# A change to a kernel

A Trainium2 kernel in raw Bass. Each change is traced through the code before it is run; then its result is given, and at the end why.

## The inputs

From the reference program:

~~~python
kernel_name = 'mk_adaln_d1_jaxref_r4_8f7cc7'
_drawn_inputs = setup_inputs
def setup_inputs(seed: int=0):
    np.random.seed(seed)
    _w = jnp.asarray
    def _L0_attn_setup():
        import jax, jax.numpy as jnp
        import numpy as np
        import math
        DIM = 256
        H = 16
        DK = DIM // H
        SEG = 128
        NN = 2
        DIL = 4
        B, L = (2, 2048)
        def _attn(q, k, v):
            scores = jnp.einsum('bshqd,bshkd->bshqk', q, k) / math.sqrt(q.shape[-1])
            a = jax.nn.softmax(scores, axis=-1)
            return jnp.einsum('bshqk,bshkd->bshqd', a, v)
        key = jax.random.key(seed)
        ks = jax.random.split(key, 9)
        scale = 1.0 / math.sqrt(DIM)
        def lin(k):
            return jax.random.normal(k, (DIM, DIM), jnp.float32) * scale
        return {'x': jax.random.normal(ks[0], (B, L, DIM), jnp.float32), 'Wq': lin(ks[1]), 'bq': jnp.zeros((DIM,), jnp.float32), 'Wk': lin(ks[2]), 'bk': jnp.zeros((DIM,), jnp.float32), 'Wv': lin(ks[3]), 'bv': jnp.zeros((DIM,), jnp.float32), 'Wo': lin(ks[4]), 'bo': jnp.zeros((DIM,), jnp.float32)}
    _L0_attn_in = _L0_attn_setup()
    def _L0_ffn_setup():
        import jax, jax.numpy as jnp
        import numpy as np
        B, N, D, E, R, K = (4, 512, 256, 8, 64, 2)
        key = jax.random.key(seed)
        ks = jax.random.split(key, 5)
        scale = 0.02
        return {'x': jax.random.normal(ks[0], (B, N, D), dtype=jnp.float32), 'gate_w': jax.random.normal(ks[1], (D, E), dtype=jnp.float32) * scale, 'Wu': jax.random.normal(ks[2], (E, D, R), dtype=jnp.float32) * scale, 'Wv': jax.random.normal(ks[3], (E, D, R), dtype=jnp.float32) * scale, 'Wo': jax.random.normal(ks[4], (E, R, D), dtype=jnp.float32) * scale}
    _L0_ffn_in = _L0_ffn_setup()
    _L0_c = _w((lambda *s: np.random.randn(*s).astype(np.float32) * 0.05)(8, 256))
    _L0_wmod = _w((lambda *s: np.random.randn(*s).astype(np.float32) * 0.05)(256, 6 * 256) * 256 ** (-0.5))
    _d = {'L0_attn_x': _L0_attn_in['x'], 'L0_attn_Wq': _L0_attn_in['Wq'], 'L0_attn_bq': _L0_attn_in['bq'], 'L0_attn_Wk': _L0_attn_in['Wk'], 'L0_attn_bk': _L0_attn_in['bk'], 'L0_attn_Wv': _L0_attn_in['Wv'], 'L0_attn_bv': _L0_attn_in['bv'], 'L0_attn_Wo': _L0_attn_in['Wo'], 'L0_attn_bo': _L0_attn_in['bo'], 'L0_ffn_gate_w': _L0_ffn_in['gate_w'], 'L0_ffn_Wu': _L0_ffn_in['Wu'], 'L0_ffn_Wv': _L0_ffn_in['Wv'], 'L0_ffn_Wo': _L0_ffn_in['Wo'], 'L0_c': _L0_c, 'L0_wmod': _L0_wmod}
    _x0 = _d['L0_attn_x']
    _d['L0_attn_x'] = jax.random.normal(jax.random.fold_in(jax.random.key(seed), 1), (8, 2048, 256), dtype=_x0.dtype)
    del _x0
    return _d
def setup_inputs(seed=0):
    import zlib
    import numpy as np
    out = dict(_drawn_inputs(seed))
    spreads = {'L0_attn_bq': (0.0, 0.8),
     'L0_attn_bk': (0.0, 0.8),
     'L0_attn_bv': (0.0, 0.1),
     'L0_attn_bo': (0.0, 0.332)}
    factors = {'L0_ffn_gate_w': 8.0, 'L0_ffn_Wu': 8.0, 'L0_ffn_Wv': 8.0, 'L0_ffn_Wo': 8.0}
    for name, (base, spread) in spreads.items():
        noise = np.random.default_rng([zlib.crc32(name.encode()), seed]).standard_normal(out[name].shape)
        drawn = base * np.exp(spread * noise) if base else spread * noise
        out[name] = jnp.asarray(drawn.astype(out[name].dtype))
    for name, factor in factors.items():
        out[name] = (out[name] * factor).astype(out[name].dtype)
    return out
~~~

## The kernel

This version passes the check below. Parts that the changes do not touch are left out, as marked.

~~~python
from contextlib import ExitStack
import concourse.bass as bass
from concourse import mybir
ALU = mybir.AluOpType
ACT = mybir.ActivationFunctionType
AX_X = mybir.AxisListType.X
F32 = mybir.dt.float32
F32R = mybir.dt.float32r
BF16 = mybir.dt.bfloat16
U32 = mybir.dt.uint32
P = 128
DIM = 256
CH = DIM // P
HEADS = 16
DK = DIM // HEADS
HP = HEADS // CH
DIL = 4
ND = P // DIL
NG = 5
NEXP, RANK = 8, 64
ER = NEXP * RANK
EPS = 1e-5
PLACES = 2 * 8 + 2
OWN = NG - 1
STACK = 6 * DK
ROWS = STACK + 2 * NG
Q_PARTS = [0, 0, 1, 0, 2, 1]
K_PARTS = [0, 1, 0, 2, 0, 1]
VW = DK + 1
HC = 32
OW = 4 * VW + HC
RING = 4
PROBS = 4
MOD_LOADS = 3
QKV_LOADS = 8
CONST_LOADS = 24
SILU_READY = 3
QKV_READY = 8
MODS_READY = 10
WEIGHTS_READY = 14
SETUP_V = 31
SETUP_A = 6
ONEHOT_READY = 6
KD_CLEAR = 10
BLOCKS_CLEAR = 11
SETUP_P = 13
def view(ap, dims):
    return bass.AP(ap.tensor, ap.offset, [ap.ap[0]] + [list(d) for d in dims])
def wait(eng, sem, value):
    if not (isinstance(value, int) and value <= 0):
        eng.wait_ge(sem, value)
def wait_apart(eng, sem, value, passed):
    if not (isinstance(value, int) and value <= 0):
        eng.wait_ge(sem, value)
        eng.sem_inc(passed, 1)
def adaln_block(nc, x, wq, bq, wk, bk, wv, bv, wo, bo, gate_w, w_up, w_gate, w_down, c, wmod, out):
    batches, length, _ = x.shape
    segs = length // P
    pairs = batches * segs // 2
    seq_pairs = segs // 2
    seq_shift = seq_pairs.bit_length() - 1
    assert seq_pairs == 1 << seq_shift and pairs % RING == 0 and 2 * RING == 8
    x_pairs = x.rearrange("b (s i p) d -> (b s) p i d", i=2, p=P)
    out_pairs = out.rearrange("b (s i p) d -> (b s) p i d", i=2, p=P)
    ctx = ExitStack()
    with ctx:
        def sb(name, shape, dt=F32):
            return ctx.enter_context(nc.sbuf_tensor(name, shape, dt))
        def sem(name):
            return ctx.enter_context(nc.semaphore(name))
        vseg_words = ND * HEADS * VW
        v_scr = nc.dram_tensor("v_scr", [batches * (segs + 4), ND, HEADS * VW], F32, kind="Internal").ap()
        g_scr = nc.dram_tensor("g_scr", [batches, 3 * DIM], F32, kind="Internal").ap()
# ... lines 74 to 84 left out
        sT_c = sb("sT_c", [P, CH, batches])
        QS = sb("QS", [P, RING, HP, CH, 2 * P], BF16)
        KS = sb("KS", [P, RING, HP, CH, 2 * P], BF16)
        KD = sb("KD", [P, HP * CH, PLACES, ND], BF16)
# ... lines 89 to 144 left out
        ps_m = [ctx.enter_context(nc.psum_tensor(f"ps_m{n}", [P, 512], F32)) for n in range(2)]
        ps_s = [ctx.enter_context(nc.psum_tensor(f"ps_s{n}", [P, 512], F32)) for n in range(2)]
        ps_o = [ctx.enter_context(nc.psum_tensor(f"ps_o{n}", [P, 512], F32)) for n in range(2)]
        ps_d = [ctx.enter_context(nc.psum_tensor(f"ps_d{n}", [P, 512], F32)) for n in range(2)]
# ... lines 149 to 155 left out
        setup_v = sem("setup_v")
        setup_p = sem("setup_p")
# ... lines 158 to 183 left out
        rs1_done = sem("rs1_done")
        h_full = sem("h_full")
        h_evac = sem("h_evac")
        h_split = sem("h_split")
        qk_evac = sem("qk_evac")
        qk_high = sem("qk_high")
        qk_split = sem("qk_split")
        v_evac = sem("v_evac")
        kd_done = sem("kd_done")
# ... lines 193 to 231 left out
        def on(pair):
            return not isinstance(pair, int) or 0 <= pair < pairs
        def done(pair):
            return min(max(pair + 1, 0), pairs) if isinstance(pair, int) else pair + 1
        def rows_of(t, pair):
            if isinstance(pair, int):
                return t[pair]
            return t[bass.ds(pair, 1)].rearrange("a p i d -> (a p) i d")
        def run_steps(eng, step):
            for p in range(-4, pairs + 2):
                step(p, p % RING)
        def seq_of(pair):
            return pair >> seq_shift
        def v_slot(pair):
            return (pair + 2 * seq_of(pair)) * 2 + 2
        @block.sync
        def _(sp):
            loads = 0
            def const_load(dst, src, loaded=const_in):
                sp.dma_start(dst, src).then_inc(loaded, 16)
                return 1
            def staged(at, n):
                return stage[:, at:at + n]
            wmod_by_rows = wmod.rearrange("(k p) n -> p k n", p=P)
# ... lines 256 to 280 left out
            for j in range(HP):
                for k in range(CH):
                    row = (2 * j + k) % HP * DK
                    loads += const_load(stage_o[row:row + DK, (j // 4) * DIM:(j // 4 + 1) * DIM],
                                        wo[(k * HP + j) * DK:(k * HP + j + 1) * DK, :])
            loads += const_load(bo8[:, :], bass.AP(bo.tensor, 0, [[0, batches], [1, DIM]]))
            loads += const_load(gatew[:, :, :], gate_w.rearrange("(k p) e -> p k e", p=P))
            assert loads == CONST_LOADS
            sp.wait_ge(setup_p, BLOCKS_CLEAR)
            for e in (0, segs + 2):
                sp.dma_start(bass.AP(v_scr.tensor, e * vseg_words,
                                     [[HEADS * VW, 2 * ND], [(segs + 4) * vseg_words, batches], [1, HEADS * VW]]),
                             view(v_blk[0:2 * ND, 0, 0, 0, 0:1], [(0, batches), (1, HEADS * VW)])
                             ).then_inc(pads_out, 16)
            def maxima(pair, u, i):
                wait_apart(sp, mT_evac, 2 * pair + i + 1, settled)
                wait_apart(sp, m_in[i], 32 * pair, settled)
                for a in range(2):
                    row = STACK + a * NG
                    sp.dma_start(QS[row:row + NG, u, :, :, i * P:(i + 1) * P].rearrange("g j k q -> g (j k) q"),
                                 mT[0:NG * HEADS, a, :]).then_inc(m_in[i], 16)
            def stacks(pair, u, n):
                if pair == 1 and n == 0:
                    sp.wait_ge(setup_v, WEIGHTS_READY)
                if pair == 2 and n == 0:
                    sp.wait_ge(setup_v, SETUP_V)
                wait_apart(sp, qk_split, 2 * pair + n + 1, settled)
                wait_apart(sp, ss_done, 16 * (pair - RING + 1), settled)
                wait_apart(sp, stack_in[n], 96 * pair, settled)
                dst = (QS, KS)[n]
                for blk, part in enumerate((Q_PARTS, K_PARTS)[n]):
                    sp.dma_start(dst[blk * DK:(blk + 1) * DK, u, :, :, :].rearrange("c j k t -> c j (k t)"),
                                 parts[:, n, part, :]).then_inc(stack_in[n], 16)
            def load_x(p, u):
                wait_apart(sp, x_loaded, 16 * p, settled)
                wait_apart(sp, xT_done, p - 1, settled)
                sp.dma_start(x_in[:, u % 2, :, :], rows_of(x_pairs, p)).then_inc(x_loaded, 16)
            def step(p, u):
                if RING <= p < pairs - RING:
                    load_x(p + 4, u)
                if p == 1:
                    sp.wait_ge(gates_out, 16)
                if p == -1:
                    sp.wait_ge(pads_out, 32)
                if on(p - 1):
                    wait_apart(sp, res_loaded, 32 * (p - 1), settled)
                    wait_apart(sp, stored, 16 * (p - 2), settled)
                    sp.dma_start(x_res[:, (u + 1) % 2, :, :], rows_of(x_pairs, p - 1)).then_inc(res_loaded, 16)
                    sp.dma_start(gates[:, (u + 1) % 2, :],
                                 bass.AP(g_scr.tensor, seq_of(p - 1) * (3 * DIM), [[0, P], [1, 3 * DIM]])
                                 ).then_inc(res_loaded, 16)
                if on(p):
                    wait_apart(sp, v_out, 16 * done(p + 1), settled)
                    wait_apart(sp, vblk_done, 2 * p, settled)
                    load_near_v(1, v_slot(p) + 1)
                if on(p + 1):
                    wait_apart(sp, v_out, 16 * done(p + 2), settled)
                    wait_apart(sp, vblk_done, 2 * p + 1, settled)
                    load_near_v(0, v_slot(p + 1))
                if on(p):
                    maxima(p, u, 1)
                a = (u + 3) % RING
                if on(p + 3):
                    for n in range(2):
                        stacks(p + 3, a, n)
                        if n == 0 and isinstance(p, int) and p < RING - 1 and on(p + 5):
                            load_x(p + 5, u + 1)
                if on(p + 1):
                    maxima(p + 1, (u + 1) % RING, 0)
                if on(p - 2):
                    wait_apart(sp, res_done, p - 1, settled)
                    sp.dma_start(rows_of(out_pairs, p - 2), x_res[:, u % 2, :, :]).then_inc(stored, 16)
                if on(p + 3):
                    wait_apart(sp, v_out, 16 * (p + 3), settled)
                    wait_apart(sp, v_evac, p + 4, settled)
                    at = v_slot(p + 3)
                    sp.dma_start(
                        bass.AP(v_scr.tensor, at * vseg_words, [[HEADS * VW, ND], [vseg_words, 2], [1, HEADS * VW]]),
                        v_own[0:P:DIL, a, :, :, :].rearrange("p i h w -> p i (h w)")).then_inc(v_out, 16)
                if p == -1:
                    sp.dma_start(g_scr, gates8[:, :]).then_inc(gates_out, 16)
            def neighbours(slot):
                return bass.AP(v_scr.tensor, (slot - 2) * vseg_words,
                               [[3 * vseg_words, 2], [HEADS * VW, ND], [1, HEADS * VW]])
            def load_near_v(i, slot):
                for half in range(2):
                    sp.dma_start(v_dil[half * 2 * ND:(half + 1) * 2 * ND, i, :],
                                 neighbours(slot + half)).then_inc(vdil_in[i], 16)
            run_steps(sp, step)
            sp.wait_ge(stored, 16 * pairs)
            sp.wait_ge(v_out, 16 * pairs)
            for n in range(2):
                sp.wait_ge(m_in[n], 32 * pairs)
                sp.wait_ge(stack_in[n], 96 * pairs)
        @block.tensor
        def _(pe):
            def split_mm(dst, stat, mov, first, last):
                (s_hi, s_lo), (m_hi, m_lo) = stat, mov
                nc.tensor.matmul(dst, s_hi, m_hi, start=first, stop=False)
                nc.tensor.matmul(dst, s_hi, m_lo, start=False, stop=False)
                return nc.tensor.matmul(dst, s_lo, m_hi, start=False, stop=last)
            def w(at, n):
                return w_hi[:, at:at + n], w_lo[:, at:at + n]
            mods = stage[:, 5120:8192].rearrange("p (k n) -> p k n", k=CH)
            def modulations(first):
                for n, m in ((0, 1), (1, 0)) if first else ((2, 4), (3, 3)):
                    for k in range(CH):
                        at = (n * CH + k) * batches
                        for kk in range(CH):
                            col = m * DIM + k * P
                            mm = nc.tensor.matmul(ps_m[0][:, at:at + batches], mods[:, kk, col:col + P],
                                                  sT_c[:, kk, :], start=(kk == 0), stop=(kk == CH - 1))
                mm.then_inc(setup_t, 1)
            def gate_rows():
                for n, m in enumerate((2, 5)):
                    for kk in range(CH):
                        mm = nc.tensor.matmul(ps_m[1][0:batches, n * DIM:(n + 1) * DIM], sT_c[:, kk, :],
                                              mods[:, kk, m * DIM:(m + 1) * DIM],
                                              start=(kk == 0), stop=(kk == CH - 1))
                mm.then_inc(setup_t, 1)
            pe.wait_ge(setup_a, 2)
            pe.wait_ge(mods_in, 16 * MOD_LOADS)
            modulations(True)
            pe.wait_ge(setup_p, KD_CLEAR)
            def bank_left(p, last, *before):
                wait(pe, *last)
                if not 2 * RING <= p < pairs - 2 * RING:
                    for use in before:
                        wait(pe, *use)
            def x_transposed(p, u):
                pe.wait_ge(ln1_done, p + 1)
                bank_left(p, (s2_done, 2 * done(p - 5)), (qk_evac, 2 * done(p - 1)))
                for k in range(CH):
                    for i in range(2):
                        mm = nc.tensor.transpose(ps_d[0][:, (2 * k + i) * P:(2 * k + i + 1) * P],
                                                 x_in[:, u % 2, i, k * P:(k + 1) * P], ident[:, :])
                mm.then_inc(xT_done, 1)
# ... lines 418 to 437 left out
            def experts_transposed(p, i):
                pe.wait_ge(s3_done, 2 * p + i + 1)
                if i == 0:
                    pe.wait_ge(s1_done, 2 * p + 2)
                else:
                    pe.wait_ge(sT_split, 2 * p + 1)
                for e in range(4):
                    mm = nc.tensor.transpose(ps_d[1][:, e * P:(e + 1) * P], s_act[:, i, e * P:(e + 1) * P],
                                             ident[:, :])
                mm.then_inc(sT_done, 1)
            def project(p, n):
                pe.wait_ge(h_split, p + 1)
                if p == 0 and n == 0:
                    pe.wait_ge(setup_v, QKV_READY)
                if n == 1:
                    bank_left(p, (mT_evac, 2 * done(p - 3)), (qk_evac, 2 * p + 1))
# ... lines 454 to 485 left out
            def g_transposed(p):
                pe.wait_ge(ln2_done, p + 1)
                pe.wait_ge(mT_evac, min(2 * p + 5, 2 * pairs) if isinstance(p, int) else 2 * p + 5)
                for k in range(CH):
                    for i in range(2):
# ... lines 491 to 493 left out
            def gate_logits(p):
                pe.wait_ge(g_evac, p + 1)
                for i in range(2):
                    for kk in range(CH):
                        mm = nc.tensor.matmul(lgts[:, i * NEXP:(i + 1) * NEXP], g32[:, kk, i * P:(i + 1) * P],
                                              gatew[:, kk, :], start=(kk == 0), stop=(kk == CH - 1))
                mm.then_inc(lg_done, 1)
            def experts_up(p, i, n):
# ... lines 502 to 504 left out
                elif n == 0:
                    bank_left(p, (y_done, done(p - 1)), (oT_split, p + 1))
                else:
                    pe.wait_ge(lg_read, p + 1)
                for kk in range(CH):
                    mm = split_mm(ps_d[1 - n][:, :],
                                  (g_hi[:, kk, i * P:(i + 1) * P], g_lo[:, kk, i * P:(i + 1) * P]),
                                  w(2048 + 1024 * n + 512 * kk, ER), kk == 0, kk == CH - 1)
                mm.then_inc(uv_done, 1)
            def near_keys(rows, j, k, r):
                return KD[0:rows, 2 * j + k, 2 * r:2 * r + 4, :].rearrange("p s n -> p (s n)")
            def scores_for_max(p, u, t):
                i, j = divmod(t, HP)
                if t == 0 and p == 0:
                    pe.wait_ge(setup_v, SETUP_V)
                if t == 0:
                    pe.wait_ge(stack_in[0], 96 * (p + 1))
                    pe.wait_ge(stack_in[1], 96 * (p + 1))
                    pe.wait_ge(kd_done, min(2 * p + 3, 2 * pairs) if isinstance(p, int) else 2 * p + 3)
                if t == HP:
                    pe.wait_ge(kd_done, 2 * done(p + 1))
                wait(pe, max_done, 16 * p + t - 1)
                bank = ps_m[t % 2]
                own = slice(i * P, (i + 1) * P)
                for k in range(CH):
                    q = QS[0:STACK, u, j, k, own]
                    nc.tensor.matmul(bank[:, 2 * k * P:(2 * k + 1) * P], q, KS[0:STACK, u, j, k, own],
                                     start=True, stop=True)
                    mm = nc.tensor.matmul(bank[:, (2 * k + 1) * P:(2 * k + 2) * P], q,
                                          near_keys(STACK, j, k, 2 * u + i), start=True, stop=True)
                mm.then_inc(sm_done, 1)
            def scores_for_exp(p, u, t):
                i, j = divmod(t, HP)
                if t == 0 and p == 0:
                    pe.wait_ge(setup_a, SETUP_A)
                    pe.wait_ge(const_in, 16 * CONST_LOADS)
                if j == 0:
                    pe.wait_ge(m_in[i], 32 * (p + 1))
                wait(pe, exp_done, 16 * p + t - 1)
                bank = ps_s[t % 2]
                own = slice(i * P, (i + 1) * P)
                for k in range(CH):
                    q = QS[0:ROWS, u, j, k, own]
                    nc.tensor.matmul(bank[:, 2 * k * P:(2 * k + 1) * P], KS[0:ROWS, u, j, k, own], q,
                                     start=True, stop=True)
                    mm = nc.tensor.matmul(bank[:, (2 * k + 1) * P:(2 * k + 2) * P],
                                          near_keys(ROWS, j, k, 2 * u + i), q, start=True, stop=True)
                mm.then_inc(ss_done, 1)
            def probs_times_v(p, u, t):
# ... lines 554 to 563 left out
                for k in range(CH):
# ... lines 565 to 569 left out
                    if n == 7:
                        mm = nc.tensor.matmul(bank[:, at + 4 * VW:at + NG * VW], pr[:, 0, :],
                                              v_own[:, u, i, k * HP + j, :], start=True, stop=True)
                if t % 2 and n < 7:
                    for h in range(4):
                        half, k = divmod(h, CH)
                        v = v_own[:, u, i, k * HP + j - 1 + half, 0:1]
                        mm = nc.tensor.matmul(bank[h * HC:(h + 1) * HC, 512 - P:512], view(v, [(1, HC)]),
                                              probs[:, (t - 1 + half) % PROBS, k, 0, :], start=True, stop=True)
                mm.then_inc(av_done, 1)
            def own_transposed(p, n):
                pe.wait_ge(own_evac, 7 * p + n + 1)
                nc.tensor.transpose(view(ps_o[n % 2][:, 4 * VW:4 * VW + 1], [(OW, 4), (1, HC)]),
                                    own_sb[:, n % 2, :], ident[:, :]).then_inc(own_back, 1)
            def step(p, u):
                for t in range(16):
                    if t in (0, 2) and on(p - 2):
                        experts_transposed(p - 2, t // 2)
                    if t == 1 and on(p + 3):
                        x_transposed(p + 3, (u + 3) % RING)
                    if t == 2 and p == -2:
                        pe.wait_ge(const_in, 16 * CONST_LOADS)
                        modulations(False)
                        gate_rows()
                    if t == 4 and on(p + 3):
                        project_v(p + 3)
                    if t == 4 and on(p):
                        maxima_transposed(p, 1)
                    if t == 5 and on(p - 1):
                        o_transposed(p - 1)
                    if t == 5 and on(p + 3):
                        project(p + 3, 1)
                    if t == 7 and on(p - 1):
                        project_out(p - 1)
                    if t in (8, 9) and on(p - 2):
                        down(p - 2, t - 8)
                    if t == 10 and on(p - 1):
                        g_transposed(p - 1)
                    if t >= 12 and on(p - 1):
                        experts_up(p - 1, (t - 12) // 2, t % 2)
                    if on(p):
                        scores_for_exp(p, u, t)
                    if on(p + 1):
                        scores_for_max(p + 1, (u + 1) % RING, t)
                    if t == 9 and on(p + 1):
                        maxima_transposed(p + 1, 0)
                    if t >= 2 and on(p):
                        probs_times_v(p, u, t - 2)
                    if t < 2 and on(p - 1):
                        probs_times_v(p - 1, (u + 3) % RING, t + 14)
                    if t == 0 and on(p - 1):
                        own_transposed(p - 1, 6)
                    if t >= 4 and t % 2 == 0 and on(p):
                        own_transposed(p, (t - 4) // 2)
                    if t == 3 and on(p + 3):
                        project(p + 3, 0)
                    if t == 11 and on(p - 1):
                        gate_logits(p - 1)
            run_steps(pe, step)
        @block.scalar
        def _(act):
            act.wait_ge(mods_in, 16 * MOD_LOADS)
            nc.scalar.activation(sT_c[:, :, :], cT[:, :, :], ACT.Tanh, scale=0.5).then_inc(setup_a, 1)
            act.wait_ge(setup_v, SILU_READY)
            nc.scalar.activation(sT_c[:, :, :], sT_c[:, :, :], ACT.Copy, scale=0.5).then_inc(setup_a, 1)
            def near_rows(near):
                nc.scalar.activation(KD[STACK:P, :, near:PLACES:4, :],
                                     view(v_ring[STACK:P, 0, 2 * HEADS * VW:2 * HEADS * VW + 1],
                                          [(0, HEADS), (0, (PLACES - near + 3) // 4), (0, ND)]),
                                     ACT.Identity, bias=onehot[STACK:P, near:near + 1]).then_inc(setup_a, 1)
            act.wait_ge(setup_p, KD_CLEAR)
            for near in range(2):
                near_rows(near)
            act.wait_ge(setup_v, MODS_READY)
            def mod(n, k, pair):
                return modT[:, bass.ds((n * CH + k) * batches + seq_of(pair), 1)]
# ... lines 646 to 672 left out
            def exps(p, t):
                act.wait_ge(ss_done, 16 * p + t + 1)
                wait(act, av_done, 16 * p + t - PROBS + (1 if t % 2 else 2))
                nc.scalar.activation(probs[:, t % PROBS, :, :, :].rearrange("p k n q -> p (k n q)"),
                                     ps_s[t % 2][:, :], ACT.Exp).then_inc(exp_done, 1)
            def own_copy(p, n):
                act.wait_ge(av_done, 16 * p + 2 * n + 2)
                wait(act, own_back, 7 * p + n - 1)
                nc.scalar.activation(own_sb[:, n % 2, :], ps_o[n % 2][:, 512 - P:512],
                                     ACT.Copy).then_inc(own_evac, 1)
            def max_evac(p, i):
                act.wait_ge(mT_done, 2 * p + i + 1)
                wait(act, m_in[1 - i], 32 * (p + i))
                nc.scalar.activation(mT[0:NG * HEADS, :, :].rearrange("p a q -> p (a q)"),
                                     maxT.bitcast(BF16), ACT.Copy).then_inc(mT_evac, 1)
            def qk_copy(p, n):
                act.wait_ge(qkv_done, 3 * p + 2 * n + 1)
                wait(act, qk_split, 2 * (p - 1) + n + 1)
                for k in range(CH):
                    ins = nc.scalar.activation(qk32[:, n, k, :], ps_d[0][:, k * 2 * P:(k + 1) * 2 * P], ACT.Identity,
                                               scale=(0.25, 1.0)[n], bias=bqk[:, n, k:k + 1])
                ins.then_inc(qk_evac, 1)
            def high_copy(p, n):
                act.wait_ge(qk_evac, 2 * p + n + 1)
                wait(act, stack_in[n], 96 * p)
                nc.scalar.activation(parts[:, n, 0, :], qk32[:, n, :, :].rearrange("p k t -> p (k t)"),
                                     ACT.Copy).then_inc(qk_high, 1)
            def s_copy(p, i):
                act.wait_ge(sT_done, 2 * p + i + 1)
                wait(act, down_done, p)
                nc.scalar.activation(sT_hi[:, i, :, :].rearrange("p e t -> p (e t)"), ps_d[1][:, :],
                                     ACT.Copy).then_inc(sT_evac, 1)
            def tanh_u(p, i):
                act.wait_ge(uv_done, 4 * p + 2 * i + 1)
                wait(act, s1_done, 2 * p + i)
                nc.scalar.activation(th[:, :], ps_d[1][:, :], ACT.Tanh, scale=0.5).then_inc(th_done, 1)
            def step(p, u):
                for t in range(16):
                    if t == 0 and on(p - 1):
                        own_copy(p - 1, 6)
                    if t >= 4 and t % 2 == 0 and on(p):
                        own_copy(p, (t - 4) // 2)
                    if t == 4 and on(p):
                        max_evac(p, 1)
                    if t == 4 and on(p + 3):
                        high_copy(p + 3, 0)
                    if t == 15 and p == -3:
                        for near in range(2, 4):
                            near_rows(near)
                    if t in (0, 2) and on(p - 2):
                        s_copy(p - 2, t // 2)
                    if t == 1 and on(p + 3):
                        act.wait_ge(xT_done, p + 4)
                        wait(act, qkv_done, 3 * (p + 3))
                        modulated(p + 3, 0, h32, h_hi, h_full).then_inc(h_evac, 1)
                    if t == 5 and on(p - 1):
                        act.wait_ge(oT_done, p)
                        wait(act, attn_done, p - 1)
                        nc.scalar.activation(oT_hi[:, :, :].rearrange("p k t -> p (k t)"), ps_d[1][:, :],
                                             ACT.Copy).then_inc(oT_evac, 1)
                    if t == 5 and on(p + 3):
                        qk_copy(p + 3, 1)
                    if t == 9 and on(p + 1):
                        max_evac(p + 1, 0)
                    if t == 10 and on(p - 1):
                        act.wait_ge(gT_done, p)
                        wait(act, uv_done, 4 * (p - 1))
                        modulated(p - 1, 2, g32, g_hi, g_full).then_inc(g_evac, 1)
                    if t in (12, 14) and on(p - 1):
                        tanh_u(p - 1, (t - 12) // 2)
                    if t == 13 and on(p - 1):
                        act.wait_ge(dlt_done, p)
                        nc.scalar.activation(ed[:, :], dlt[:, :], ACT.Exp).then_inc(ed_done, 1)
                    if on(p):
                        exps(p, t)
                    if t == 3 and on(p + 3):
                        qk_copy(p + 3, 0)
                    if t == 7 and on(p + 2):
                        if isinstance(p, int) and p == -2:
                            near_copy(0, 0, 0)
                        near_copy(p + 2, (u + 2) % RING, 1)
                    if t == 6 and on(p + 3):
                        high_copy(p + 3, 1)
                    if t == 6 and on(p):
                        v_blocks(p, 1)
                    if t == 11 and on(p + 1):
                        v_blocks(p + 1, 0)
                    if t == 14 and on(p + 3) and not (isinstance(p, int) and p == -3):
                        near_copy(p + 3, (u + 3) % RING, 0)
            run_steps(act, step)
        @block.vector
        def _(dve):
            setup = [0]
            def setup_inc(ins):
                ins.then_inc(setup_v, 1)
                setup[0] += 1
                dve.wait_ge(setup_v, setup[0])
            setup_inc(nc.vector.memset(v_own[:, :, :, :, DK:VW], 1.0))
            setup_inc(nc.vector.memset(v_ring[:, :, 2 * HEADS * VW:2 * HEADS * VW + 16], 0.0))
# ... lines 772 to 777 left out
            def ordered(w):
                return w[:, 0:2 * CH * DIM].rearrange("p (b c j) -> p b c j", c=DK, j=HP)
            def low(at, raw):
                n = raw.shape[-1]
                return nc.vector.tensor_tensor(w_lo[:, at:at + n], raw, w_hi[:, at:at + n].bitcast(F32), ALU.subtract)
            def qkv_weights():
                dve.wait_ge(qkv_in, 16 * QKV_LOADS)
                setup_inc(nc.vector.tensor_copy(ordered(w_hi), by_channel))
                setup_inc(nc.vector.tensor_tensor(ordered(w_lo), by_channel, ordered(w_hi).bitcast(F32),
                                                  ALU.subtract))
                setup_inc(nc.vector.tensor_copy(w_hi[:, values], stage[:, values]))
                setup_inc(low(2 * CH * DIM, stage[:, values]))
                setup_inc(nc.vector.tensor_scalar(bqk[:, 0, :], bqk[:, 0, :], 0.25, None, ALU.mult))
                assert setup[0] == QKV_READY
            def modulations(first):
                half = CH * batches
                for n in range(2) if first else range(2, 4):
                    setup_inc(nc.vector.tensor_scalar(modT[:, n * half:(n + 1) * half],
                                                      ps_m[0][:, n * half:(n + 1) * half],
                                                      1.0 if n % 2 == 0 else 0.0, None, ALU.add))
            def other_weights():
                dve.wait_ge(const_in, 16 * CONST_LOADS)
                rest = slice(2048, 5120)
                setup_inc(nc.vector.tensor_copy(w_hi[:, 1536:2048], stage_o))
                setup_inc(nc.vector.tensor_copy(w_hi[:, rest], stage[:, rest]))
                setup_inc(low(1536, stage_o))
                setup_inc(low(2048, stage[:, rest]))
                assert setup[0] == WEIGHTS_READY
            def gate_rows():
                raw = gates8[:, 0:2 * DIM]
                setup_inc(nc.vector.tensor_copy(raw, ps_m[1][0:batches, :]))
                setup_inc(nc.vector.tensor_scalar(gtmp[:, 0, :], raw, 0.25, None, ALU.max))
                setup_inc(nc.vector.scalar_tensor_tensor(out=gtmp[:, 0, :], in0=raw, scalar=0.0, in1=gtmp[:, 0, :],
                                                         op0=ALU.is_ge, op1=ALU.mult))
                setup_inc(nc.vector.tensor_scalar(gtmp[:, 1, :], raw, -0.25, None, ALU.min))
                setup_inc(nc.vector.scalar_tensor_tensor(out=gtmp[:, 1, :], in0=raw, scalar=0.0, in1=gtmp[:, 1, :],
                                                         op0=ALU.is_lt, op1=ALU.mult))
                setup_inc(nc.vector.tensor_tensor(raw, gtmp[:, 0, :], gtmp[:, 1, :], ALU.add))
                setup_inc(nc.vector.tensor_tensor(gates8[:, 2 * DIM:3 * DIM], gates8[:, 0:DIM], bo8[:, :], ALU.mult))
            def own_rows():
                dve.wait_ge(setup_p, SETUP_P)
                for u in range(RING):
                    rows = KS[STACK:P, u, :, :, :].rearrange("p j k t -> p (j k t)")
                    setup_inc(nc.vector.tensor_scalar(rows, rows, onehot[STACK:P, OWN:NG], None, ALU.add))
            def block_sums():
                dve.wait_ge(pads_out, 32)
                for g in range(4):
                    setup_inc(nc.vector.memset(v_blk[g * ND:(g + 1) * ND, :, :, g, DK:VW], 4.0))
            def layer_norm_stats(src, st, mv, ve, free_sem, free_val, own, at, done):
                for i in range(2):
                    nc.vector.bn_stats(st[:, i, :], src(i)).then_inc(own, 1)
                wait_apart(dve, own, at + 2, settled)
                for i in range(2):
                    nc.vector.bn_aggr(mv[:, i, :], st[:, i, :]).then_inc(own, 1)
                dve.wait_ge(own, at + 4)
                wait(dve, free_sem, free_val)
                nc.vector.tensor_scalar(ve[:, :], mv[:, :, 1], EPS, None, ALU.add).then_inc(done, 1)
            def norm1_stats(p, u):
                dve.wait_ge(x_loaded, 16 * (p + 1))
                layer_norm_stats(lambda i: x_in[:, u % 2, i, :], st1, mv1, ve1, rs1_done, p, own_ln1, 4 * p, ln1_var)
            def norm1(p, u):
                dve.wait_ge(rs1_done, p + 1)
                for i in range(2):
                    ins = nc.vector.tensor_scalar(x_in[:, u % 2, i, :], x_in[:, u % 2, i, :], mv1[:, i, 0:1],
                                                  rs1[:, i:i + 1], ALU.subtract, ALU.mult)
                ins.then_inc(ln1_done, 1)
# ... lines 844 to 867 left out
            def normalise(p, n):
                if n < 7:
                    dve.wait_ge(own_back, 7 * p + n + 1)
                else:
                    dve.wait_ge(av_done, 16 * p + 2 * n + 2)
                i, jj = divmod(n, 4)
                if jj == 0:
                    wait(dve, osum_done, 2 * p + i)
                bank = ps_o[n % 2]
                r = rsum[:, n % 2, :]
                nc.vector.reciprocal(r.rearrange("p (h g) -> p h g", h=4),
                                     view(bank[:, DK:DK + 1], [(OW, 4), (VW, NG)])).then_inc(own_nm, 1)
                dve.wait_ge(own_nm, 8 * p + n + 1)
                nc.vector.tensor_tensor(o_grp[:, 4 * jj:4 * jj + 4, :, :],
                                        view(bank[:, 0:1], [(OW, 4), (VW, NG), (1, DK)]),
                                        view(r, [(NG, 4), (1, NG), (0, DK)]), ALU.mult).then_inc(norm_done, 1)
# ... lines 884 to 900 left out
            def norm2_stats(p, u):
                dve.wait_ge(x1_done, p + 1)
                layer_norm_stats(lambda i: x_res[:, u % 2, i, :], st2, mv2, ve2, rs2_done, p, own_ln2, 4 * p, ln2_var)
# ... lines 904 to 953 left out
            def low_part(dst, full, high, done):
                nc.vector.tensor_tensor(dst, full, high.bitcast(F32), ALU.subtract).then_inc(done, 1)
            def flat(t):
                return t.rearrange("p k t -> p (k t)")
            def s_low(p, i):
                dve.wait_ge(sT_evac, 2 * p + i + 1)
                low_part(flat(sT_lo[:, i, :, :]), ps_d[1][:, :], flat(sT_hi[:, i, :, :]), sT_split)
            def step(p, u):
                for t in range(16):
                    if t == 15 and p == -3:
                        other_weights()
                    if t == 15 and p == -2:
                        dve.wait_ge(setup_t, 3)
                        modulations(False)
                        gate_rows()
                        own_rows()
                        block_sums()
                        assert setup[0] == SETUP_V
                    if t == 4 and p == 0:
                        dve.wait_ge(gates_out, 16)
                    if t == 0 and on(p - 2):
                        gated_v(p - 2, 1)
                    if t == 0 and on(p):
                        max_parts(p, 1)
                    if t in (0, 2) and on(p - 2):
                        s_low(p - 2, t // 2)
                    if t == 1 and on(p - 1):
# ... lines 981 to 1008 left out
                    if t == 4 and on(p + 3):
                        v_copy(p + 3, (u + 3) % RING)
                    if t >= 5 and t % 2 and on(p):
                        normalise(p, (t - 5) // 2)
                    if on(p + 1):
                        maxima(p + 1, t)
                    if t == 1 and on(p - 1):
                        normalise(p - 1, 7)
            norm1_stats(0, 0)
            norm1(0, 0)
            qkv_weights()
            dve.wait_ge(setup_t, 1)
            modulations(True)
            assert setup[0] == MODS_READY
            run_steps(dve, step)
        @block.gpsimd
        def _(pool):
            nc.gpsimd.memset(onehot[:, :], 0.0).then_inc(setup_p, 1)
            nc.gpsimd.memset(ident[:, :], 0.0).then_inc(setup_p, 1)
            nc.gpsimd.memset(identb[:, :], 0.0).then_inc(setup_p, 1)
            nc.gpsimd.memset(neg_half[:, :], -0.5).then_inc(setup_p, 1)
            pool.wait_ge(setup_p, 4)
            count = 4
            for a in range(2):
                nc.gpsimd.affine_select(out=onehot[STACK:P, :], in_=onehot[STACK:P, :], compare_op=ALU.not_equal,
                                        fill=1.0, base=-a * NG, pattern=[[-1, NG]],
                                        channel_multiplier=1).then_inc(setup_p, 1)
                count += 1
                pool.wait_ge(setup_p, count)
            assert count == ONEHOT_READY
            for m in (ident, identb):
                nc.gpsimd.affine_select(out=m[:, :], in_=m[:, :], compare_op=ALU.not_equal, fill=1.0, base=0,
                                        pattern=[[-1, P]], channel_multiplier=1).then_inc(setup_p, 1)
            nc.gpsimd.iota(iota8[:, :], pattern=[[1, NEXP]], base=0, channel_multiplier=0,
                           allow_small_or_imprecise_dtypes=True).then_inc(setup_p, 1)
            nc.gpsimd.memset(view(KD[0:STACK, 0, 0, 0:2].bitcast(F32), [(PLACES * ND // 2, HEADS), (1, 3 * ND // 2)]),
                             0.0).then_inc(setup_p, 1)
            nc.gpsimd.memset(v_blk[:, :, :, :, :], 0.0).then_inc(setup_p, 1)
            def clear_own_rows(first):
                nc.gpsimd.memset(view(KS[STACK:P, first, 0, 0, 0:2].bitcast(F32), [(1, 4096)]),
                                 0.0).then_inc(setup_p, 1)
            pool.wait_ge(setup_p, BLOCKS_CLEAR)
            def qk_parts(p, n):
                pool.wait_ge(qk_high, 2 * p + n + 1)
                x32 = qk32[:, n, :, :].rearrange("p k t -> p (k t)")
                high, mid, low = (parts[:, n, s, :] for s in range(3))
                at = 2 * (2 * p + n)
                nc.gpsimd.tensor_tensor(x32, x32, high, ALU.subtract).then_inc(own_qk, 1)
                wait_apart(pool, own_qk, at + 1, settled)
                nc.gpsimd.tensor_scalar(mid, x32, 1.0, 0.0, ALU.mult, ALU.add).then_inc(own_qk, 1)
                pool.wait_ge(own_qk, at + 2)
                nc.gpsimd.tensor_tensor(low, x32, mid, ALU.subtract).then_inc(qk_split, 1)
            def sum_groups(p, i):
                pool.wait_ge(norm_done, 8 * p + 4 * i + 4)
                wait(pool, oT_done, p)
                at = 2 * (2 * p + i)
                o = o_grp
                nc.gpsimd.tensor_tensor(o[:, :, 0:2, :], o[:, :, 0:2, :], o[:, :, 2:4, :],
                                        ALU.add).then_inc(own_os, 1)
                pool.wait_ge(own_os, at + 1)
                nc.gpsimd.tensor_tensor(o_sum[:, i, :, :], o[:, :, 0, :], o[:, :, 1, :],
                                        ALU.add).then_inc(own_os, 1)
                pool.wait_ge(own_os, at + 2)
                nc.gpsimd.tensor_tensor(o_sum[:, i, :, :], o_sum[:, i, :, :], o[:, :, 4, :],
                                        ALU.add).then_inc(osum_done, 1)
            def flat(t):
                return t[:, :, :].rearrange("p k t -> p (k t)")
            def expert_weight(p, i):
                pool.wait_ge(s2_done, 2 * p + i + 1)
                pool.wait_ge(w_done, p + 1)
                nc.gpsimd.tensor_tensor(s_act[:, i, :].rearrange("p (e r) -> p e r", e=NEXP),
                                        s_act[:, i, :].rearrange("p (e r) -> p e r", e=NEXP),
                                        view(wexp[:, i, 0:1], [(1, NEXP), (0, RANK)]),
                                        ALU.mult).then_inc(s3_done, 1)
            def last_sum(p, u):
                pool.wait_ge(y_done, p + 1)
                nc.gpsimd.tensor_tensor(x_res[:, u % 2, :, :], x_res[:, u % 2, :, :], y32[:, :, :],
                                        ALU.add).then_inc(res_done, 1)
            def inv_std(ve, rs, var, p, done):
                pool.wait_ge(var, p + 1)
                nc.gpsimd.tensor_tensor(rs[:, :], ve[:, :], neg_half[:, :], ALU.pow).then_inc(done, 1)
            def step(p, u):
                for t in range(16):
                    if t == 0 and on(p - 2):
                        expert_weight(p - 2, 1)
                    if t == 1 and on(p + 3):
                        pool.wait_ge(h_evac, p + 4)
                        wait(pool, qkv_done, 3 * (p + 3))
                        nc.gpsimd.tensor_tensor(flat(h_lo), flat(h32), flat(h_hi).bitcast(F32),
                                                ALU.subtract).then_inc(h_split, 1)
                    if t == 2 and on(p - 1):
                        sum_groups(p - 1, 1)
                    if t == 3 and on(p - 1):
                        pool.wait_ge(res_loaded, 32 * p)
                        r = (u + 1) % 2
                        nc.gpsimd.tensor_tensor(x_res[:, r, :, :], x_res[:, r, :, :],
                                                view(gates[:, r, 2 * DIM:2 * DIM + 1], [(0, 2), (1, DIM)]),
                                                ALU.add).then_inc(xb_done, 1)
                    if t == 4 and on(p + 4):
                        inv_std(ve1, rs1, ln1_var, p + 4, rs1_done)
                    if t == 7 and p in (-4, -2):
                        pool.wait_ge(*((rs1_done, 1) if p == -4 else (qk_split, 4)))
                        clear_own_rows(p + 4)
                        pool.wait_ge(setup_p, SETUP_P if p == -2 else SETUP_P - 1)
                    if t in (4, 6) and on(p + 3):
                        qk_parts(p + 3, (t - 4) // 2)
                    if t == 8 and on(p - 1):
                        inv_std(ve2, rs2, ln2_var, p - 1, rs2_done)
                    if t == 10 and on(p - 2):
                        last_sum(p - 2, u)
                    if t == 12 and on(p):
                        sum_groups(p, 0)
                    if t == 14 and on(p - 1):
                        expert_weight(p - 1, 0)
            run_steps(pool, step)
_INS = ["L0_attn_x", "L0_attn_Wq", "L0_attn_bq", "L0_attn_Wk", "L0_attn_bk", "L0_attn_Wv", "L0_attn_bv",
        "L0_attn_Wo", "L0_attn_bo", "L0_ffn_gate_w", "L0_ffn_Wu", "L0_ffn_Wv", "L0_ffn_Wo", "L0_c", "L0_wmod"]
_OUTS = [((8, 2048, 256), "float32")]
def kernel(**inputs):
# ... lines 1128 to 1133 left out
    for name in _INS:
        a = _np.ascontiguousarray(inputs[name])
        arrays[f"in_{name}_dram"] = a
        args.append(nc.dram_tensor(f"in_{name}_dram", a.shape, _mybir.dt.from_np(a.dtype), kind="ExternalInput").ap())
    for i, (shape, dtype) in enumerate(_OUTS):
        dt = _mybir.dt.from_np(_np.dtype(dtype))
        args.append(nc.dram_tensor(f"out_{i}_dram", shape, dt, kind="ExternalOutput").ap())
# ... lines 1141 to 1145 left out
~~~

## The check

Each version is built for the chip and then run in the instruction-level simulator with its race detector on. The run must end, and the outputs must be finite and agree with the reference within bounds. A version can fail by a data race, a semaphore race, a deadlock, NaN or inf, wrong values, a read of memory that it has not written, or a refusal by the build. The simulator fills memory that was never written with NaN and refuses most reads of bytes that still belong to an earlier tile.

## Change 1, to the kernel above

~~~diff
--- before.py
+++ after.py
@@ -35,9 +35,10 @@
 QKV_LOADS = 8
 CONST_LOADS = 24
 SILU_READY = 3
-QKV_READY = 8
-MODS_READY = 10
+MODS_READY = 5
+QKV_READY = 10
 WEIGHTS_READY = 14
+OTHERS_READY = 29
 SETUP_V = 31
 SETUP_A = 6
 ONEHOT_READY = 6
@@ -303,7 +304,7 @@
                 if pair == 1 and n == 0:
                     sp.wait_ge(setup_v, WEIGHTS_READY)
                 if pair == 2 and n == 0:
-                    sp.wait_ge(setup_v, SETUP_V)
+                    sp.wait_ge(setup_v, OTHERS_READY)
                 wait_apart(sp, qk_split, 2 * pair + n + 1, settled)
                 wait_apart(sp, ss_done, 16 * (pair - RING + 1), settled)
                 wait_apart(sp, stack_in[n], 96 * pair, settled)
@@ -388,13 +389,13 @@
                         at = (n * CH + k) * batches
                         for kk in range(CH):
                             col = m * DIM + k * P
-                            mm = nc.tensor.matmul(ps_m[0][:, at:at + batches], mods[:, kk, col:col + P],
+                            mm = nc.tensor.matmul(ps_o[0][:, at:at + batches], mods[:, kk, col:col + P],
                                                   sT_c[:, kk, :], start=(kk == 0), stop=(kk == CH - 1))
                 mm.then_inc(setup_t, 1)
             def gate_rows():
                 for n, m in enumerate((2, 5)):
                     for kk in range(CH):
-                        mm = nc.tensor.matmul(ps_m[1][0:batches, n * DIM:(n + 1) * DIM], sT_c[:, kk, :],
+                        mm = nc.tensor.matmul(ps_o[1][0:batches, n * DIM:(n + 1) * DIM], sT_c[:, kk, :],
                                               mods[:, kk, m * DIM:(m + 1) * DIM],
                                               start=(kk == 0), stop=(kk == CH - 1))
                 mm.then_inc(setup_t, 1)
@@ -515,8 +516,6 @@
                 return KD[0:rows, 2 * j + k, 2 * r:2 * r + 4, :].rearrange("p s n -> p (s n)")
             def scores_for_max(p, u, t):
                 i, j = divmod(t, HP)
-                if t == 0 and p == 0:
-                    pe.wait_ge(setup_v, SETUP_V)
                 if t == 0:
                     pe.wait_ge(stack_in[0], 96 * (p + 1))
                     pe.wait_ge(stack_in[1], 96 * (p + 1))
@@ -536,6 +535,7 @@
             def scores_for_exp(p, u, t):
                 i, j = divmod(t, HP)
                 if t == 0 and p == 0:
+                    pe.wait_ge(setup_v, SETUP_V)
                     pe.wait_ge(setup_a, SETUP_A)
                     pe.wait_ge(const_in, 16 * CONST_LOADS)
                 if j == 0:
@@ -587,7 +587,7 @@
                         experts_transposed(p - 2, t // 2)
                     if t == 1 and on(p + 3):
                         x_transposed(p + 3, (u + 3) % RING)
-                    if t == 2 and p == -2:
+                    if t == 6 and p == -2:
                         pe.wait_ge(const_in, 16 * CONST_LOADS)
                         modulations(False)
                         gate_rows()
@@ -686,6 +686,8 @@
                 nc.scalar.activation(mT[0:NG * HEADS, :, :].rearrange("p a q -> p (a q)"),
                                      maxT.bitcast(BF16), ACT.Copy).then_inc(mT_evac, 1)
             def qk_copy(p, n):
+                if p == 0:
+                    act.wait_ge(setup_v, QKV_READY)
                 act.wait_ge(qkv_done, 3 * p + 2 * n + 1)
                 wait(act, qk_split, 2 * (p - 1) + n + 1)
                 for k in range(CH):
@@ -716,9 +718,8 @@
                         max_evac(p, 1)
                     if t == 4 and on(p + 3):
                         high_copy(p + 3, 0)
-                    if t == 15 and p == -3:
-                        for near in range(2, 4):
-                            near_rows(near)
+                    if t == 2 and p in (-2, -1):
+                        near_rows(p + 4)
                     if t in (0, 2) and on(p - 2):
                         s_copy(p - 2, t // 2)
                     if t == 1 and on(p + 3):
@@ -793,7 +794,7 @@
                 half = CH * batches
                 for n in range(2) if first else range(2, 4):
                     setup_inc(nc.vector.tensor_scalar(modT[:, n * half:(n + 1) * half],
-                                                      ps_m[0][:, n * half:(n + 1) * half],
+                                                      ps_o[0][:, n * half:(n + 1) * half],
                                                       1.0 if n % 2 == 0 else 0.0, None, ALU.add))
             def other_weights():
                 dve.wait_ge(const_in, 16 * CONST_LOADS)
@@ -805,7 +806,7 @@
                 assert setup[0] == WEIGHTS_READY
             def gate_rows():
                 raw = gates8[:, 0:2 * DIM]
-                setup_inc(nc.vector.tensor_copy(raw, ps_m[1][0:batches, :]))
+                setup_inc(nc.vector.tensor_copy(raw, ps_o[1][0:batches, :]))
                 setup_inc(nc.vector.tensor_scalar(gtmp[:, 0, :], raw, 0.25, None, ALU.max))
                 setup_inc(nc.vector.scalar_tensor_tensor(out=gtmp[:, 0, :], in0=raw, scalar=0.0, in1=gtmp[:, 0, :],
                                                          op0=ALU.is_ge, op1=ALU.mult))
@@ -814,9 +815,9 @@
                                                          op0=ALU.is_lt, op1=ALU.mult))
                 setup_inc(nc.vector.tensor_tensor(raw, gtmp[:, 0, :], gtmp[:, 1, :], ALU.add))
                 setup_inc(nc.vector.tensor_tensor(gates8[:, 2 * DIM:3 * DIM], gates8[:, 0:DIM], bo8[:, :], ALU.mult))
-            def own_rows():
-                dve.wait_ge(setup_p, SETUP_P)
-                for u in range(RING):
+            def own_rows(first):
+                dve.wait_ge(setup_p, SETUP_P if first else SETUP_P - 1)
+                for u in range(first, first + 2):
                     rows = KS[STACK:P, u, :, :, :].rearrange("p j k t -> p (j k t)")
                     setup_inc(nc.vector.tensor_scalar(rows, rows, onehot[STACK:P, OWN:NG], None, ALU.add))
             def block_sums():
@@ -960,14 +961,16 @@
                 low_part(flat(sT_lo[:, i, :, :]), ps_d[1][:, :], flat(sT_hi[:, i, :, :]), sT_split)
             def step(p, u):
                 for t in range(16):
-                    if t == 15 and p == -3:
+                    if t == 15 and p == -2:
                         other_weights()
-                    if t == 15 and p == -2:
                         dve.wait_ge(setup_t, 3)
                         modulations(False)
                         gate_rows()
-                        own_rows()
                         block_sums()
+                        own_rows(0)
+                        assert setup[0] == OTHERS_READY
+                    if t == 15 and p == -1:
+                        own_rows(2)
                         assert setup[0] == SETUP_V
                     if t == 4 and p == 0:
                         dve.wait_ge(gates_out, 16)
@@ -1016,10 +1019,10 @@
                         normalise(p - 1, 7)
             norm1_stats(0, 0)
             norm1(0, 0)
-            qkv_weights()
             dve.wait_ge(setup_t, 1)
             modulations(True)
             assert setup[0] == MODS_READY
+            qkv_weights()
             run_steps(dve, step)
         @block.gpsimd
         def _(pool):
@@ -1106,10 +1109,10 @@
                                                 ALU.add).then_inc(xb_done, 1)
                     if t == 4 and on(p + 4):
                         inv_std(ve1, rs1, ln1_var, p + 4, rs1_done)
-                    if t == 7 and p in (-4, -2):
-                        pool.wait_ge(*((rs1_done, 1) if p == -4 else (qk_split, 4)))
-                        clear_own_rows(p + 4)
-                        pool.wait_ge(setup_p, SETUP_P if p == -2 else SETUP_P - 1)
+                    if t == 2 and p in (-2, -1):
+                        pool.wait_ge(h_split, p + 4)
+                        clear_own_rows(2 * p + 4)
+                        pool.wait_ge(setup_p, SETUP_P if p == -1 else SETUP_P - 1)
                     if t in (4, 6) and on(p + 3):
                         qk_parts(p + 3, (t - 4) // 2)
                     if t == 8 and on(p - 1):
~~~

### Trace

1. The diff, in order.
- Constants: `MODS_READY` 10 to 5, `QKV_READY` 8 to 10, new `OTHERS_READY = 29`.
- `stacks` for pair 2 waits `OTHERS_READY`, not `SETUP_V`.
- PE `modulations` and `gate_rows` write `ps_o[0]`, `ps_o[1]` instead of `ps_m`.
- `scores_for_max` loses its `SETUP_V` wait; `scores_for_exp` gains it.
- PE's second modulations move from t=2 to t=6 of p=-2.
- `qk_copy(0, n)` waits `QKV_READY`.
- ACT `near_rows(2)`, `near_rows(3)` move to t=2 of p=-2 and p=-1.
- DVE reads `ps_o`; `own_rows` is split in pairs of ring slots; `other_weights` moves to p=-2; `own_rows(2)` goes to p=-1; `qkv_weights` follows `modulations(True)`.
- Pool clears KS slots 0,1 at p=-2 and slots 2,3 at p=-1, after `h_split`.

2. Do the `setup_v` counts agree? The old 8 minus the five increments of `qkv_weights` leaves 3 before it. `modulations(True)` adds 2: 5. `qkv_weights` adds 5: 10. `other_weights` adds 4: 14. Then `modulations(False)` 2 gives 16, `gate_rows` 7 gives 23, `block_sums` 4 gives 27, `own_rows(0)` 2 gives 29, and `own_rows(2)` 2 gives 31. Every assert holds. `setup_p` runs 11, 12 (p=-2), 13 (p=-1); `own_rows(0)` waits 12 and `own_rows(2)` waits 13. `setup_a` still reaches 6.

3. PSUM bank `ps_o[0]`: can PE's second batch meet DVE's first read? That read is done at `setup_v` 5. PE waits 10 in `project(0, 0)` at p=-3, before t=6 of p=-2. The columns also differ: 0 to 31, then 32 to 63, and `start=True` clears bits, not data, as the Trainium skill's PSUM page states.
The next printed `ps_o` use is attention: `probs_times_v(0, ., 0)` at p=0, t=2. PE has passed `pe.wait_ge(setup_v, SETUP_V)` at p=0, t=0, after DVE's reads at counts 15 to 17. `own_copy` and `normalise` follow `av_done` or `own_back`. The middle of `probs_times_v` and the banks of `project_v` are left out; in steady state `ps_o` holds open attention results through the step, so nothing printed puts another user there.

4. What did the removed `SETUP_V` wait in `scores_for_max(0)` protect? It kept `ps_m` from being overwritten while DVE read modulations; those now sit in `ps_o`. The operands are `QS[0:STACK]`, `KS[0:STACK]` and KD rows 0 to 95, guarded by `stack_in` 96 and `kd_done` 3, then 4 from t=8. KD's clear is covered by PE's `setup_p, KD_CLEAR`.
At p=-1 Pool, DVE and ACT write KS and KD rows 96 to 127 while PE reads rows 0 to 95. These partitions are disjoint.
PE first reads the rows above 95 in `scores_for_exp(0)`, behind `SETUP_V` and `SETUP_A`.

5. Does ACT lose an order it had through that wait? `v_blocks(0, 0)` at p=-1, t=11 writes into `v_blk` near `block_sums`; its body is left out. ACT first runs `max_evac(0, 0)` at t=9, which waits `mT_done` 1. That comes from PE's `maxima_transposed(0, 0)`, which needs DVE's maxima of p=-1. DVE issues those after `block_sums`, whose completions `setup_inc` has waited for. The PE wait itself is left out, but transposing finished maxima is that function's input. The order survives.

6. The weights are read later. Are they overwritten first? `stage` spans 8192 words; its allocation is left out, but one QS ring slot is 8·2·256·2 = 8192 bytes, or 2048 words, which matches the guards in `stacks`. Pair 0 would touch words 0 to 2047, of which `qkv_weights` reads 0 to 1535, before `project`. Pair 1 waits 14, after `rest` and `stage_o` have been read. Pair 2 waits 29, which follows `dve.wait_ge(setup_t, 3)`, so PE has finished with `mods`.
`stage_o` is also unseen. Could it lie under KS slots 2,3 rows 96 and up, cleared at p=-1? The old clear waited `qk_split` 4, whose chain reached `norm1(1)`'s `ln1_done` 2 in the visible waits. The new `h_split` 3 reaches `ln1_done` 3 by the same path, one step later, just as `other_weights` moved one step later. The relation is kept if it existed. SP's other destinations come after its wait for 14.

7. Is there a cycle? SP at p=-2 stops in `stacks(1, ., 0)` until DVE's `other_weights` at t=15. Before that, DVE's step needs x of pair 2, which SP loaded at p=-3 by `load_x(p + 5, ...)`. The `norm1` call sites are left out, but Pool's `inv_std(..., p + 4, ...)` places pair 2 in that step. `v_copy(1)` needs PE's `project_v(1)` at t=4. `const_in` loads and the pads all precede SP's loop. `setup_t` 3 comes from PE at t=6. `setup_p` 12 comes at Pool p=-2, t=2, after `h_split` 2, which needs ACT t=1. None waits for `stacks(1)`. ACT's `near_copy(1, ., 0)` at t=14 may wait for it, but DVE needs nothing from ACT that late.
At p=-1, `stacks(2, ., 0)` needs 29, all in DVE's p=-2. At p=0 PE waits 31: DVE p=-1, t=15 needs maxima of earlier t, fed by PE's p=-1, and Pool's 13 at t=2. That closes without a cycle.

8. Start of the program: DVE waits `setup_t` 1 before `qkv_weights`. PE's first modulations need `setup_a` 2, which needs `SILU_READY` 3, already past. ACT at `MODS_READY` 5 no longer implies the scaled `bqk`; `act.wait_ge(setup_v, QKV_READY)` in `qk_copy` restores that. modT's second half is read at p=1 after `gT_done`, from a PE already past 31.

9. `near_rows(2)`: places 2, 6, 10, 14 are four, and (18−2+3)//4 = 4. For near 3 it is 18//4 = 4. The zeros it reads sit at words 544 to 559 of `v_ring`, past a ring slot's 2·16·17 = 544 values of `v_own`; no printed writer touches them after the memset. `clear_own_rows(2)` covers 4096 words, exactly slots 2 and 3.

10. `gates8` goes out at SP p=-1 after SP has waited for 29, and `gate_rows` ends at 23. `own_rows(2)` finishes long before pair 2's exponent scores.

11. No fault is found. The riskiest new access is setup's use of `ps_o`, closed by the `SETUP_V` wait in `scores_for_exp`; the residual risk lies in the unseen aliasing of `stage_o`. The forecast is that the version passes.

Verdict before the run: it passes the check (chance of passing: 87 in 100).

### Result

The version passed the check. It also gave the right result on a Trainium2 chip.

## Why change 1 passed

A near version failed with a data race:

~~~text
PsumBankConflict: PSUM bank conflict (core 0): PE WRITE(ps_m0) and the earlier DVE READ(ps_m0) both use PSUM bank 0, partitions 0-31, and nothing orders them: the earlier instruction is DVE instruction #39 and engine PE is only synchronized with DVE instructions through #37.
Prior Instruction I-40699 : DVE TensorScalarPtr wait:S[setup_v]>=15 out=[dt.float32@modT_set+48:[[65, 128], [1, 16]]] in=[dt.float32@ps_m0_set+48:[[512, 128], [1, 16]], 0] op0=AluOpType.add reverse0=False op1=AluOpType.bypass reverse1=False apply_transpose=False is_tensor_scalar_addr=False is_scalar_tensor_tensor=False is_tensor_tensor_scan=False negate_second_output=False  update:S[setup_v]++1
[cut]
~~~

From that version to this one:

~~~diff
--- before.py
+++ after.py
@@ -390,5 +390,5 @@
                         for kk in range(CH):
                             col = m * DIM + k * P
-                            mm = nc.tensor.matmul(ps_m[0][:, at:at + batches], mods[:, kk, col:col + P],
+                            mm = nc.tensor.matmul(ps_o[0][:, at:at + batches], mods[:, kk, col:col + P],
                                                   sT_c[:, kk, :], start=(kk == 0), stop=(kk == CH - 1))
                 mm.then_inc(setup_t, 1)
@@ -396,5 +396,5 @@
                 for n, m in enumerate((2, 5)):
                     for kk in range(CH):
-                        mm = nc.tensor.matmul(ps_m[1][0:batches, n * DIM:(n + 1) * DIM], sT_c[:, kk, :],
+                        mm = nc.tensor.matmul(ps_o[1][0:batches, n * DIM:(n + 1) * DIM], sT_c[:, kk, :],
                                               mods[:, kk, m * DIM:(m + 1) * DIM],
                                               start=(kk == 0), stop=(kk == CH - 1))
@@ -795,5 +795,5 @@
                 for n in range(2) if first else range(2, 4):
                     setup_inc(nc.vector.tensor_scalar(modT[:, n * half:(n + 1) * half],
-                                                      ps_m[0][:, n * half:(n + 1) * half],
+                                                      ps_o[0][:, n * half:(n + 1) * half],
                                                       1.0 if n % 2 == 0 else 0.0, None, ALU.add))
             def other_weights():
@@ -807,5 +807,5 @@
             def gate_rows():
                 raw = gates8[:, 0:2 * DIM]
-                setup_inc(nc.vector.tensor_copy(raw, ps_m[1][0:batches, :]))
+                setup_inc(nc.vector.tensor_copy(raw, ps_o[1][0:batches, :]))
                 setup_inc(nc.vector.tensor_scalar(gtmp[:, 0, :], raw, 0.25, None, ALU.max))
                 setup_inc(nc.vector.scalar_tensor_tensor(out=gtmp[:, 0, :], in0=raw, scalar=0.0, in1=gtmp[:, 0, :],
~~~

The place most easily broken is setup's borrowed PSUM. The change deletes `pe.wait_ge(setup_v, SETUP_V)` from `scores_for_max`, so at p=-1 PE may write `bank = ps_m[t % 2]` while DVE's setup reads, issued at t=15 of p=-2, are unfinished.

The near version kept setup in `ps_m`. Its message names a PE write of `ps_m0` against DVE's read of `ps_m0` at offset 48, which is the n=3 half of `modulations(False)`. The PE instruction is not printed; the write is likely the first `scores_for_max(0, 0, 0)`. The passing version puts the modulations and their read in `ps_o[0]`, and the gate rows in `ps_o[1]`. The printed part of the message names no clash on `ps_m[1]`, and no run shown here tests one alone.

In the passing version the next use of `ps_o` that the printed code points to is `probs_times_v(0, ., 0)` (its bank is left out, but `own_copy` and `normalise` read its results from `ps_o`), which PE issues after the `pe.wait_ge(setup_v, SETUP_V)` now in `scores_for_exp`. DVE's setup reads of PSUM are increments 4, 5 and 15 to 17, below 31. Before the change, the deleted wait protected `ps_m`.

The rule comes from the message, and from the Trainium skill's PSUM page: two engines may not touch one bank and quadrant at once, whichever columns they use.

The trace in hindsight. Steps 3 and 4 decided it: the removed wait guarded `ps_m`, and the wait for 31 guards `ps_o`. Two sentences are false. Step 6 ends "SP's other destinations come after its wait for 14"; SP waits for 14 at p=-2, but at p=-3 it already fills `x_in` by `load_x(2, ...)` and KS slot 0 by `stacks(0, ., 1)`. Step 9 says "The zeros it reads sit at words 544 to 559"; every step in the `near_rows` view is 0, so it reads word 544 alone, and 544 to 559 is what the memset clears. Neither alters the verdict. Steps 3, 5, 6 and 7 leaned on left-out lines: the bank of `project_v`, the wait in `maxima_transposed`, the place of `stage_o`, and the `norm1` calls. The simulator run reported no race and no deadlock there. The chip run, stated separately, gave the right result.

To carry over. When a change removes an engine's wait before its first write to a PSUM bank, list every earlier access by another engine to that bank and quadrant, read or write, and check that each has moved to another bank or is still ordered before that write, for example by a wait that remains.
